# A change to a kernel

A Trainium2 kernel in raw Bass for eight cores. Each change is traced through the code before it is run; then its result is given, and at the end why.

## The inputs

The reference program's inputs, by name, type and shape, before any split over the cores:

~~~text
x: float32 [4, 512, 512]
ctx_1024: float32 [4, 512, 256]
g_xattn: float32 [2]
g_ffn: float32 [2]
L0_xattn_Wq: float32 [128, 256]
L0_xattn_bq: float32 [128]
L0_xattn_Wk: float32 [128, 256]
L0_xattn_bk: float32 [128]
L0_ffn_w_gate_up: float32 [4096, 512]
L0_ffn_w_down: float32 [512, 2048]
L1_xattn_Wq: float32 [512, 2048]
L1_xattn_Wk: float32 [256, 2048]
L1_xattn_Wv: float32 [256, 2048]
L1_xattn_Wo: float32 [2048, 512]
L1_xattn_gq: float32 [128]
L1_xattn_gk: float32 [128]
L1_ffn_gate_w: float32 [512, 8]
L1_ffn_w1: float32 [8, 512, 256]
L1_ffn_b1: float32 [8, 256]
L1_ffn_w2: float32 [8, 256, 512]
L1_ffn_b2: float32 [8, 512]
L1_ffn_shared_w1: float32 [512, 512]
L1_ffn_shared_b1: float32 [512]
L1_ffn_shared_w2: float32 [512, 512]
L1_ffn_shared_b2: float32 [512]
~~~

## The kernel

This version passes the check below. Parts that the changes do not touch are left out, as marked.

~~~python
from contextlib import ExitStack
import numpy as np
from concourse import mybir
F32 = mybir.dt.float32
F32R = mybir.dt.float32r
ALU = mybir.AluOpType
ACT = mybir.ActivationFunctionType
AX_X = mybir.AxisListType.X
CORES = 8
P = 128
B, S, D = 4, 512, 512
N = B * S // CORES
HALVES = S // N
T = N // P
SC = S // P
DC = D // P
CC = 256 // P
INTER = 2048
GCOLS = 256
IC = GCOLS // P
SWIGLU_GROUPS = INTER // GCOLS
H, HD = 16, 128
PAIRS = H // 2
QUADS = H // 4
E = 8
EXPERT_GROUPS = E + 2
EPS = 1e-5
TILE = 1024
COL_BQ, COL_BK, COL_GQ, COL_GK, COL_B1 = 4, 5, 6, 7, 8
NCOL = COL_B1 + EXPERT_GROUPS * IC
RAW_SLOTS, RING = 3, 4
WARM_UP, KEEP_WARM = 7, (6, 5)
SWIGLU_FILL = {
# ... lines 34 to 41 left out
SWIGLU_ORDER = []
# ... lines 43 to 45 left out
EVAC_ORDER = []
# ... lines 47 to 56 left out
HEAD_FILL = [[("V", 0, 0)], [("V", 0, 1), ("V", 0, 2)], [("V", 0, 3)], [("K", 0, t) for t in range(4)],
             [("V", 1, t) for t in range(4)]]
GAP_FILL = [("V", 2, t) for t in range(4)] + [("V", 3, t) for t in range(4)]
KV_TASKS = [x for x in sum(HEAD_FILL, []) + SWIGLU_ORDER + GAP_FILL if x[0] in ("K", "KT", "V")]
GAP_BANKS = [2, 3, 6, 7] + [2, 3, 6, 7, 3, 6, 7, 3]
KV_BANK = [0] + [2 + n % 2 for n in range(1, len(KV_TASKS) - len(GAP_BANKS))] + GAP_BANKS
OUT_FIRST = {h: [(h - 1, t) for t in range(T)] for h in range(1, H)}
for _h, _late in ((9, []), (10, []), (11, []), (12, []), (13, [(8, 1), (9, 1)]), (14, [(10, 1)]), (15, [(11, 1)])):
    OUT_FIRST[_h] = [(_h - 1, 0)] + _late
OUT_LAST = [(12, 1), (13, 1), (15, 0), (14, 1), (15, 1)]
OUT_ORDER = [x for h in range(1, H) for x in OUT_FIRST[h]] + OUT_LAST
QUERY_LEAD = 3
FIRST_RELEASES = {h: [("Wq", h // 2 + 1)] for h in range(1, 12, 2)}
SECOND_RELEASES = {h: [("Wo", h // 2 - 1)] for h in range(3, 10, 2)}
FIRST_RELEASES[14] = [("Wo", 4), ("Wq", 7)]
SECOND_RELEASES[15] = [("Wo", 5)]
ATTENTION_TILES = [("Wq", 1)] + [x for p in range(2, PAIRS) for x in (("Wq", p), ("Wo", p - 2))] + [
    ("Wo", PAIRS - 2), ("Wo", PAIRS - 1)]
EXPERT_TILES = [("w1", 0)] + [x for g in range(1, EXPERT_GROUPS) for x in (("w1", g), ("w2", g - 1))] + [
    ("w2", EXPERT_GROUPS - 1)]
LAST_PARTS = [(t, slice(0, D)) for t in range(T - 1)] + [(T - 1, slice(n * D // 2, (n + 1) * D // 2)) for n in range(2)]
SWIGLU_TILES = [(x[0], x[1]) for x in SWIGLU_ORDER if x[0] in "gud" or (x[0] in ("K", "V") and x[2] == 3)]
TILES = [("V", 0), ("K", 0), ("V", 1)] + SWIGLU_TILES + [("V", 2), ("Wq", 0), ("V", 3)] + ATTENTION_TILES + EXPERT_TILES
TILE_AT = {tile: i for i, tile in enumerate(TILES)}
LO_ON_VECTOR = [tile[0] in ("g", "d", "w2") or tile in (("V", 0), ("K", 1), ("K", 2), ("V", 2)) for tile in TILES]
def lo_count(i):
    return LO_ON_VECTOR[:i + 1].count(LO_ON_VECTOR[i])
def wo_count(h, t):
    return OUT_ORDER.index((h, t)) + 1
def kv_at(task):
    return KV_TASKS.index(task)
def kv_done(n):
    return KV_BANK[:n + 1].count(KV_BANK[n])
def kv_count(kind, task):
    return [x[0] for x in KV_TASKS[:kv_at(task) + 1]].count(kind)
def three(nc, out, a_hi, a_lo, b_hi, b_lo, first, last):
    nc.tensor.matmul(out, a_hi, b_hi, start=first, stop=False)
    nc.tensor.matmul(out, a_hi, b_lo, start=False, stop=False)
    return nc.tensor.matmul(out, a_lo, b_hi, start=False, stop=last)
def expert_parts(g):
    return LAST_PARTS if g == EXPERT_GROUPS - 1 else [(t, slice(0, D)) for t in range(T)]
def f32(ap):
    return ap.bitcast(F32)
def build(nc, x_in, ctx_in, wa_in, wkv_in, wb_in, wc_in, wd_in, cols_in, gate_in, b2_in, out):
    ctx = ExitStack()
    with ctx:
        def sb(name, shape, dt=F32):
            return ctx.enter_context(nc.sbuf_tensor(name, shape, dt))
        def sem(name):
            return ctx.enter_context(nc.semaphore(name))
        X = sb("X", [P, T, D])
        XN = sb("XN", [P, T, D])
        P32 = XN
        RAW = sb("RAW", [P, RAW_SLOTS, TILE])
        SQ = sb("SQ", [P, 512])
        IDENT = sb("IDENT", [P, P])
        COLS = sb("COLS", [P, NCOL])
        GATE_RAW = sb("GATE_RAW", [P, DC, E])
        B2_RAW = sb("B2_RAW", [E + 1, D])
        TRI = sb("TRI", [P, E, E])
        TG = sb("TG", [P, 4])
        GQK = sb("GQK", [P, 1])
        ONE = sb("ONE", [P, 2])
        WARM = sb("WARM", [P, 2])
        ST = sb("ST", [P, T, 6])
        MV = sb("MV", [P, T, 2])
        VE = sb("VE", [P, T])
        RSTD = sb("RSTD", [P, T])
        NHALF = sb("NHALF", [P, 4 * SC])
        NMAX = sb("NMAX", [P, SC])
        SUMS = sb("SUMS", [P, SC])
        RSUM = sb("RSUM", [P, SC])
        NB = sb("NB", [P, T])
        SSK = sb("SSK", [P, SC, 4])
        RK = sb("RK", [P, SC, 4])
        VQ = sb("VQ", [P, 2 * T])
        SQ_Q = sb("SQ_Q", [P, 2 * HD])
        RQ = sb("RQ", [P, 2, 2, T])
        XTh = sb("XTh", [P, DC, N], F32R)
        XTl = sb("XTl", [P, DC, N], F32R)
        W_hi = sb("W_hi", [P, RING, TILE], F32R)
        W_lo = sb("W_lo", [P, RING, TILE], F32R)
        CP = sb("CTX_OR_PROBS", [P, 2, TILE], F32R)
        QH = sb("HIDDEN_OR_QUERIES", [P, 2, 512], F32R)
        KT = sb("KT", [P, H * 2 * S], F32R)
        V012 = sb("V012", [P, 3, 2, SC, 512], F32R)
        with nc.sbuf_tensor("WORK", [P, 4096], F32) as WORK:
            pass
        V3 = sb("V3", [P, 2, SC, 512], F32R)
        PS = ctx.enter_context(nc.psum_tensor("PS", [P, 8, 512], F32))
# ... lines 147 to 149 left out
        def keys(h):
            return KT[:, 2 * S * h:2 * S * h + S], KT[:, 2 * S * h + S:2 * S * (h + 1)]
        def values(q):
            v = V012[:, q] if q < 3 else V3
            return v[:, 0], v[:, 1]
# ... lines 155 to 160 left out
        ln_stat, ln_mv, ln_ve, ln_rstd, ln_xn, ln_tr, ln_hi, ln_lo = (
            sem("ln_" + n) for n in ("stat", "mv", "ve", "rstd", "xn", "tr", "hi", "lo"))
        kv_mm = sem("kv_mm")
        kv_free = {bank: sem(f"kv_free{bank}") for bank in (0, 2, 3, 6, 7)}
        k_sum, k_eps, k_rms, k_norm, v_hi, kt_hi = (sem(n) for n in ("k_sum", "k_eps", "k_rms", "k_norm", "v_hi", "kt_hi"))
        a_qk_mm, a_qk_hi, a_qk_lo, a_e_mm, a_max, a_exp, a_rsum, a_nrm, a_t_mm, a_t_hi, a_t_lo, a_o_mm, a_acc = (
            sem("a_" + n) for n in ("qk_mm", "qk_hi", "qk_lo", "e_mm", "max", "exp", "rsum", "nrm", "t_mm", "t_hi", "t_lo",
                                    "o_mm", "acc"))
        g_mm, u_mm, silu, h32, h_hi, h_lo, d_mm, b_acc = (
            sem("b_" + n) for n in ("g_mm", "u_mm", "silu", "h32", "h_hi", "h_lo", "d_mm", "acc"))
        q_mm, q_cp, q_sq, qt_mm, q_hi, q_lo, vq, rq, s_mm, c_max, c_nb, c_exp, c_rsum, c_nrm, c_t_mm, c_t_hi, c_t_lo = (
            sem("c_" + n) for n in ("q_mm", "q_cp", "q_sq", "qt_mm", "q_hi", "q_lo", "vq", "rq", "s_mm", "max", "nb", "exp", "rsum", "nrm",
                                    "t_mm", "t_hi", "t_lo"))
        pv_mm, o_hi, o_lo, wo_mm, c_acc = (sem("c_" + n) for n in ("pv_mm", "o_hi", "o_lo", "wo_mm", "acc"))
        gate_ld, gate_hi, gate_lo, b2_hi, b2_lo, tri = (sem("d_" + n) for n in ("gate_ld", "gate_hi", "gate_lo", "b2_hi", "b2_lo", "tri"))
        lgt_mm, lgt, lg_mm, lg, gate_exp, gate_step, gates, gt_mm, gt_hi, gt_lo = (
            sem("d_" + n) for n in ("lgt_mm", "lgt", "lg_mm", "lg", "gate_exp", "gate_step", "gates", "gt_mm", "gt_hi", "gt_lo"))
        e1_mm, e32, e_hi, e_lo, e2_mm, d_acc, stored = (
            sem("d_" + n) for n in ("e1_mm", "e32", "e_hi", "e_lo", "e2_mm", "acc", "stored"))
        def tile_source(tile):
            kind, k = tile
            if kind in ("K", "V"):
                return wkv_in[k, "KV".index(kind)]
            if kind in ("g", "u", "d"):
                return wb_in[k, "gud".index(kind)]
            if kind in ("Wq", "Wo"):
                return wc_in[k, ("Wq", "Wo").index(kind)]
            return wd_in[k, ("w1", "w2").index(kind)]
        def tile_done(tile):
            kind, k = tile
            return {"K": (kv_mm, 0), "V": (kv_mm, 0), "g": (g_mm, k + 1), "u": (u_mm, k + 1), "d": (d_mm, T * (k + 1)),
                    "Wq": (q_mm, 2 * k + 2), "Wo": (wo_mm, max(wo_count(2 * k + j, t) for j in range(2) for t in range(T)) if kind == "Wo" else 0), "w1": (e1_mm, IC * (k + 1)),
                    "w2": (e2_mm, T * (k + 1))}[kind] if kind not in ("K", "V") else (kv_mm, kv_at((kind, k, 3)) + 1)
        def raw_of(i):
            slot = (i + 2) % RAW_SLOTS
            return slot, (i + 2) // RAW_SLOTS + (slot > 0)
        def parts(tile):
            slot = TILE_AT[tile] % RING
            return W_hi[:, slot, :], W_lo[:, slot, :]
        def wait_tile(pe, tile):
            i = TILE_AT[tile]
            pe.wait_ge(w_lo[LO_ON_VECTOR[i]], lo_count(i))
        def tile_hi(act, i):
            slot, loads = raw_of(i)
            act.wait_ge(raw_ld[slot], 16 * loads)
            if i >= RING:
                act.wait_ge(*tile_done(TILES[i - RING]))
            nc.scalar.activation(W_hi[:, i % RING, :], RAW[:, slot, :], ACT.Copy).then_inc(w_hi, 1)
        def tile_lo(eng, ops, i):
            eng.wait_ge(w_hi, i + 1)
            ops.tensor_tensor(W_lo[:, i % RING, :], RAW[:, raw_of(i)[0], :], f32(W_hi[:, i % RING, :]),
                              ALU.subtract).then_inc(w_lo[LO_ON_VECTOR[i]], 1)
        def lo_after(eng, ops, tile):
            i = TILE_AT[tile] + RING
            if i < len(TILES) and LO_ON_VECTOR[i] == (ops is nc.vector):
                tile_lo(eng, ops, i)
        def tile_after(act, tile):
            i = TILE_AT[tile] + RING
            if i < len(TILES):
                tile_hi(act, i)
        LN_BANKS = [[0, 1], [4, 5], [4, 5], [4, 5]]
        def ln_stats(dve, k, t):
            nc.vector.bn_stats(ST[:, t, :], X[:, t, :]).then_inc(ln_stat, 1)
            dve.wait_ge(ln_stat, T * k + t + 1)
            nc.vector.bn_aggr(MV[:, t, :], ST[:, t, :]).then_inc(ln_mv, 1)
        def ln_rsqrt(pool, k):
            for t in range(T):
                pool.wait_ge(ln_mv, T * k + t + 1)
                nc.gpsimd.tensor_scalar(VE[:, t:t + 1], MV[:, t, 1:2], EPS, None, ALU.add).then_inc(ln_ve, 1)
                pool.wait_ge(ln_ve, T * k + t + 1)
                nc.gpsimd.tensor_tensor(RSTD[:, t:t + 1], VE[:, t:t + 1], NHALF[:, 0:1], ALU.pow).then_inc(ln_rstd, 1)
        def ln_scale(dve, k, t):
            dve.wait_ge(ln_rstd, T * k + t + 1)
            nc.vector.tensor_scalar(XN[:, t, :], X[:, t, :], MV[:, t, 0:1], RSTD[:, t:t + 1], ALU.subtract,
                                    ALU.mult).then_inc(ln_xn, 1)
        def ln_transpose(pe, k, t):
            pe.wait_ge(ln_xn, T * k + t + 1)
            for c in range(DC):
                last = nc.tensor.transpose(PS[:, LN_BANKS[k][t], c * P:(c + 1) * P], XN[:, t, c * P:(c + 1) * P], IDENT[:, :])
            last.then_inc(ln_tr, 1)
        def ln_tile(k, t):
            rows = slice(t * P, (t + 1) * P)
            return PS[:, LN_BANKS[k][t], :].rearrange("p (c n) -> p c n", c=DC), XTh[:, :, rows], XTl[:, :, rows]
        def ln_hi_part(act, k, t):
            bank, hi, _ = ln_tile(k, t)
            act.wait_ge(ln_tr, T * k + t + 1)
            nc.scalar.activation(hi, bank, ACT.Copy).then_inc(ln_hi, 1)
        def ln_lo_part(dve, k, t):
            bank, hi, lo = ln_tile(k, t)
            dve.wait_ge(ln_hi, T * k + t + 1)
            nc.vector.tensor_tensor(lo, bank, f32(hi), ALU.subtract).then_inc(ln_lo, 1)
# ... lines 252 to 271 left out
        def kv_scalar(act, task):
            kind, q, t = task
            n = kv_at(task)
            act.wait_ge(kv_mm, n + 1)
            bank = PS[:, KV_BANK[n], :]
            if kind == "K":
                nc.scalar.activation(K32[:, t, :], bank, ACT.Copy).then_inc(kv_free[KV_BANK[n]], 1)
            elif kind == "KT":
                nc.scalar.activation(keys(4 * q + t)[0], bank, ACT.Copy, scale=GQK[:, 0:1]).then_inc(kt_hi, 1)
            else:
                nc.scalar.activation(values(q)[0][:, t, :], bank, ACT.Copy).then_inc(v_hi, 1)
        def kv_vector(dve, task):
            kind, q, t = task
            n = kv_at(task)
            bank = PS[:, KV_BANK[n], :]
            if kind == "K":
                dve.wait_ge(kv_free[KV_BANK[n]], kv_done(n))
                if q:
                    dve.wait_ge(k_rms, SC * (q - 1) + t + 1)
                if q or t:
                    dve.wait_ge(k_sum, SC * q + t)
                for h in range(4):
                    k = K32[:, t, h * HD:(h + 1) * HD]
                    last = nc.vector.scalar_tensor_tensor(SQ[:, h * HD:(h + 1) * HD], k, 1.0, k, ALU.mult, ALU.mult,
                                                          accum_out=SSK[:, t, h:h + 1])
                last.then_inc(k_sum, 1)
            elif kind == "KT":
                kh, kl = keys(4 * q + t)
                dve.wait_ge(kt_hi, kv_count("KT", task))
                nc.vector.scalar_tensor_tensor(kl, bank, GQK[:, 0:1], f32(kh), ALU.mult, ALU.subtract).then_inc(
                    kv_free[KV_BANK[n]], 1)
            else:
                vh, vl = values(q)
                dve.wait_ge(v_hi, kv_count("V", task))
                nc.vector.tensor_tensor(vl[:, t, :], bank, f32(vh[:, t, :]), ALU.subtract).then_inc(kv_free[KV_BANK[n]], 1)
        def k_scale(pool, q, t):
            n = SC * q + t + 1
            pool.wait_ge(k_sum, n)
            nc.gpsimd.tensor_scalar(SSK[:, t, :], SSK[:, t, :], HD * EPS, None, ALU.add).then_inc(k_eps, 1)
            pool.wait_ge(k_eps, n)
            nc.gpsimd.tensor_tensor(RK[:, t, :], SSK[:, t, :], NHALF[:, 0:4], ALU.pow).then_inc(k_rms, 1)
            pool.wait_ge(k_rms, n)
            k = K32[:, t, :].rearrange("p (h d) -> p h d", h=4)
            nc.gpsimd.tensor_tensor(k, k, RK[:, t, :].unsqueeze(2).to_broadcast([P, 4, HD]), ALU.mult).then_inc(k_norm, 1)
        AP32 = WORK[:, 0:2048].rearrange("p (t n) -> p t n", t=SC)
        APTh = KT[:, 8192:10240].rearrange("p (c m) -> p c m", c=SC)
        APTl = KT[:, 10240:12288].rearrange("p (c m) -> p c m", c=SC)
        QKh = KT[:, 12288:13312].rearrange("p (j n) -> p j n", j=2)
        QKl = KT[:, 13312:14336].rearrange("p (j n) -> p j n", j=2)
        WAh = KT[:, 14336:14848].rearrange("p (c n) -> p c n", c=CC)
        WAl = KT[:, 14848:15360].rearrange("p (c n) -> p c n", c=CC)
        SIL, H32 = WORK[:, 0:512], WORK[:, 512:1024]
        Hh, Hl = (QH[:, k, :].rearrange("p (i n) -> p i n", i=IC) for k in range(2))
        Qh, Ql = (QH[:, k, :].rearrange("p (h n) -> p h n", h=2) for k in range(2))
        def head_parts(h):
            at = 2 * S * h
            return KT[:, at:at + N], KT[:, at + N:at + 2 * N]
        EH = [[KT[:, 2048 * s + 512 * k:2048 * s + 512 * (k + 1)].rearrange("p (i n) -> p i n", i=IC) for k in range(2)]
              for s in range(2)]
        E32 = [XN[:, t, :] for t in range(T)]
        GWh, GWl = (KT[:, 4096 + 32 * k:4096 + 32 * (k + 1)].rearrange("p (c e) -> p c e", c=DC) for k in range(2))
        B2h, B2l = (KT[0:E + 1, 5120 + 512 * k:5120 + 512 * (k + 1)] for k in range(2))
        GTh, GTl = (KT[0:E + 1, 6144 + N * k:6144 + N * (k + 1)] for k in range(2))
        def expert_bank(g, n):
            return E2_BANK[g % 2] + n if n < T else E2_BANK[1 - g % 2]
        BIAS = [COLS[:, COL_BQ:COL_BQ + 1], COLS[:, COL_BK:COL_BK + 1]]
        A_QK_BANK = [2, 3]
        GATE_BANK, UP_BANK = [6, 4], [7, 5]
        Q_BANK, O_BANK, S_BANK, T_BANK = 2, 3, 4, 6
        LG_BANK, GT_BANK, E1_BANK, E2_BANK = 0, 1, [2, 3], [4, 6]
        Q32 = SQ
        LOG = SQ[:, 0:16].rearrange("p (t e) -> p t e", t=T)
        RANK = SQ[:, 16:32].rearrange("p (t e) -> p t e", t=T)
        GATES = SQ[:, 32:50].rearrange("p (t e) -> p t e", t=T)
        GS = SQ[:, 50:66].rearrange("p (t e) -> p t e", t=T)
        LGT = XN[0:E, 1, 0:N]
        LMAX, GSUM = SQ[:, 66:68], SQ[:, 68:70]
        CMP, CEQ = (SQ[:, 192 + 128 * k:320 + 128 * k].rearrange("p (t e j) -> p t e j", t=T, e=E) for k in range(2))
        with nc.Block() as block:
            @block.sync
            def _(sp):
# ... lines 353 to 373 left out
            def _(pool):
# ... lines 375 to 385 left out
                def tile_after(tile):
                    lo_after(pool, nc.gpsimd, tile)
                def query_rms(p):
                    pool.wait_ge(q_sq, T * (p + 1))
                    nc.gpsimd.tensor_scalar(VQ[:, :], VQ[:, :], HD * EPS, None, ALU.add).then_inc(vq, 1)
                    pool.wait_ge(vq, p + 1)
                    if p >= 2:
                        pool.wait_ge(c_exp, T * 2 * (p - 1))
                    nc.gpsimd.tensor_tensor(RQ[:, p % 2].rearrange("p h t -> p (h t)"), VQ[:, :], NHALF[:, 0:2 * T],
                                            ALU.pow).then_inc(rq, 1)
                ln_rsqrt(pool, 0)
                for i in range(RING):
# ... lines 398 to 427 left out
            def _(act):
                for c in range(CC):
                    act.wait_ge(ctx_ld[c], 16)
                    nc.scalar.activation(CTh[:, c, :], RAW[:, 0, c * S:(c + 1) * S], ACT.Copy).then_inc(ctx_hi, 1)
                act.wait_ge(cols_ld, 16)
                nc.scalar.activation(TG[:, :], COLS[:, 0:4], ACT.Tanh).then_inc(tanh_done, 1)
                tile_hi(act, 0)
                for j in range(2):
                    act.wait_ge(a_qk_mm, j + 1)
                    nc.scalar.activation(QKh[:, j, :], PS[:, A_QK_BANK[j], :], ACT.Identity, bias=BIAS[j]).then_inc(a_qk_hi, 1)
                kv_scalar(act, HEAD_FILL[0][0])
                tile_hi(act, 1)
                for t in range(SC):
                    act.wait_ge(a_max, t + 1)
                    nc.scalar.activation(AP32[:, t, :], PS[:, 4 + t, :], ACT.Exp, bias=NMAX[:, t:t + 1],
                                         accum_out=SUMS[:, t:t + 1]).then_inc(a_exp, 1)
                for t in range(T):
                    ln_hi_part(act, 0, t)
                for task in HEAD_FILL[1]:
                    kv_scalar(act, task)
                for c in range(SC):
                    act.wait_ge(a_t_mm, c + 1)
                    nc.scalar.activation(APTh[:, c, :], PS[:, 4 + c, :], ACT.Copy).then_inc(a_t_hi, 1)
                for task in HEAD_FILL[2]:
                    kv_scalar(act, task)
# ... lines 453 to 460 left out
                tile_after(act, ("K", 0))
                for task in HEAD_FILL[4][1:]:
                    kv_scalar(act, task)
                nc.scalar.activation(WARM[:, 0:1], ONE[:, 0:1], ACT.Silu).then_inc(warm, 1)
                tile_after(act, ("V", 1))
                def hidden_hi(g):
                    act.wait_ge(h32, g + 1)
                    if g:
                        act.wait_ge(d_mm, T * g)
                    nc.scalar.activation(QH[:, 0, :], H32, ACT.Copy).then_inc(h_hi, 1)
                for block_ in EVAC_ORDER:
                    kind, g = block_[:2]
                    if kind == "split":
                        tile_after(act, g)
                    elif kind == "g":
                        act.wait_ge(g_mm, g + 1)
                        if g:
                            act.wait_ge(h32, g)
                        nc.scalar.activation(SIL, PS[:, GATE_BANK[g % 2], :], ACT.Silu).then_inc(silu, 1)
                    elif kind == "u":
                        if g == 0:
                            hidden_hi(0)
                    elif kind == "d":
                        if g + 1 < SWIGLU_GROUPS:
                            hidden_hi(g + 1)
                    else:
                        kv_scalar(act, block_)
                def copy_queries(p, t):
                    act.wait_ge(q_mm, T * p + t + 1)
                    if p:
                        act.wait_ge(q_sq, T * (p - 1) + t + 1)
                    pair = slice(t * 2 * HD, (t + 1) * 2 * HD)
                    nc.scalar.activation(Q32[:, pair], PS[:, Q_BANK, pair], ACT.Copy).then_inc(q_cp, 1)
                def split_queries(p):
                    act.wait_ge(qt_mm, p + 1)
                    if p:
                        act.wait_ge(s_mm, T * 2 * p)
                    nc.scalar.activation(QH[:, 0, :], PS[:, Q_BANK, :], ACT.Copy).then_inc(q_hi, 1)
                def exps(h, t):
                    if h and t == 0:
                        act.wait_ge(c_t_mm, 2 * h)
                    act.wait_ge(c_nb, T * h + t + 1)
                    nc.scalar.activation(P32[:, t, :], PS[:, S_BANK + t, :], ACT.Exp, bias=NB[:, t:t + 1],
                                         scale=RQ[:, h // 2 % 2, h % 2, t:t + 1],
                                         accum_out=SUMS[:, t:t + 1]).then_inc(c_exp, 1)
                def head_hi(h):
                    act.wait_ge(pv_mm, h + 1)
                    nc.scalar.activation(head_parts(h)[0], PS[:, O_BANK, 0:N], ACT.Copy).then_inc(o_hi, 1)
                for task in GAP_FILL[:3]:
                    kv_scalar(act, task)
                for t in range(T):
                    ln_hi_part(act, 2, t)
                kv_scalar(act, GAP_FILL[3])
                tile_after(act, ("V", 2))
                for t in range(T):
                    copy_queries(0, t)
                    kv_scalar(act, GAP_FILL[4 + t])
                split_queries(0)
                act.wait_ge(warm, 1)
                nc.scalar.activation(WARM[:, 0:1], ONE[:, 0:1], ACT.Exp).then_inc(warm, 1)
                kv_scalar(act, GAP_FILL[6])
                tile_after(act, ("Wq", 0))
                exps(0, 0)
                exps(0, 1)
                kv_scalar(act, GAP_FILL[7])
                copy_queries(1, 0)
                tile_after(act, ("V", 3))
                for h in range(H):
                    if h:
                        head_hi(h - 1)
                    for j in range(2):
                        act.wait_ge(c_t_mm, 2 * h + j + 1)
                        if h and j == 0:
                            act.wait_ge(pv_mm, h)
                        nc.scalar.activation(CP[:, 0, 512 * j:512 * (j + 1)], PS[:, T_BANK + j, :], ACT.Copy).then_inc(c_t_hi, 1)
                    for tile in FIRST_RELEASES.get(h, []):
                        tile_after(act, tile)
                    if h == 0:
                        copy_queries(1, 1)
                    if h + 1 < H:
                        exps(h + 1, 0)
                    if 0 < h < H - QUERY_LEAD and h % 2 == 0:
                        copy_queries((h + QUERY_LEAD) // 2, 1)
                    if h + 1 < H:
                        exps(h + 1, 1)
                    if h + QUERY_LEAD < H and h % 2:
                        copy_queries((h + QUERY_LEAD) // 2, 0)
                    for tile in SECOND_RELEASES.get(h, []):
                        tile_after(act, tile)
                    if h % 2 == 0 and h + 2 < H:
                        split_queries(h // 2 + 1)
                    if h == 8:
                        act.wait_ge(gate_ld, 32)
                        act.wait_ge(s_mm, T * 7)
                        nc.scalar.activation(GWh, GATE_RAW[:, :, :], ACT.Copy).then_inc(gate_hi, 1)
                        nc.scalar.activation(B2h, B2_RAW[:, :], ACT.Copy).then_inc(b2_hi, 1)
                head_hi(H - 1)
                act.wait_ge(warm, 2)
                nc.scalar.activation(WARM[:, 0:1], ONE[:, 0:1], ACT.Gelu).then_inc(warm, 1)
                tile_after(act, ("Wo", PAIRS - 2))
                def expert_hi(g):
                    act.wait_ge(e32, IC * (g + 1))
                    if g >= 2:
                        act.wait_ge(e2_mm, T * (g - 1))
                    nc.scalar.activation(EH[g % 2][0].rearrange("p i n -> p (i n)"), E32[g % 2], ACT.Copy).then_inc(e_hi, 1)
                for t in range(T):
                    ln_hi_part(act, 3, t)
                tile_after(act, ("Wo", PAIRS - 1))
                act.wait_ge(lgt_mm, 1)
                nc.scalar.activation(LGT, PS[0:E, GT_BANK, 0:N], ACT.Copy).then_inc(lgt, 1)
                for g in range(EXPERT_GROUPS):
                    if g >= 2:
                        act.wait_ge(e_lo, g - 1)
                    for i in range(IC):
# ... lines 575 to 578 left out
                        nc.scalar.activation(E32[g % 2][:, i * N:(i + 1) * N], PS[:, E1_BANK[g % 2], i * N:(i + 1) * N], ACT.Gelu,
                                             bias=COLS[:, b1:b1 + 1]).then_inc(e32, 1)
                    expert_hi(g)
                    tile_after(act, ("w1", g))
                    if g == 1:
                        act.wait_ge(lg, 1)
                        nc.scalar.activation(LOG, LOG, ACT.Exp).then_inc(gate_exp, 1)
                    if g == 3:
                        act.wait_ge(gt_mm, 1)
                        nc.scalar.activation(GTh, PS[0:E + 1, GT_BANK, 0:N], ACT.Copy).then_inc(gt_hi, 1)
                    if g:
                        tile_after(act, ("w2", g - 1))
            @block.vector
            def _(dve):
# ... lines 593 to 595 left out
                nc.vector.tensor_tensor(WAl.rearrange("p c n -> p (c n)"), RAW[:, 1, 0:512],
                                        f32(WAh.rearrange("p c n -> p (c n)")), ALU.subtract).then_inc(wa_lo, 1)
                for c in range(CC):
                    dve.wait_ge(ctx_hi, c + 1)
                    nc.vector.tensor_tensor(CTl[:, c, :], RAW[:, 0, c * S:(c + 1) * S], f32(CTh[:, c, :]),
                                            ALU.subtract).then_inc(ctx_lo, 1)
                dve.wait_ge(x_ld, 16)
                for t in range(T):
# ... lines 604 to 606 left out
                nc.vector.tensor_scalar(GQK[:, :], COLS[:, COL_GQ:COL_GQ + 1], COLS[:, COL_GK:COL_GK + 1], float(np.sqrt(HD)),
                                        ALU.mult, ALU.mult).then_inc(gqk_done, 1)
                for j in range(2):
                    dve.wait_ge(a_qk_hi, j + 1)
                    nc.vector.scalar_tensor_tensor(QKl[:, j, :], PS[:, A_QK_BANK[j], :], BIAS[j], f32(QKh[:, j, :]),
                                                   ALU.add, ALU.subtract).then_inc(a_qk_lo, 1)
                for t in range(T):
                    ln_scale(dve, 0, t)
                kv_vector(dve, HEAD_FILL[0][0])
                for t in range(SC):
                    dve.wait_ge(a_e_mm, t + 1)
                    nc.vector.tensor_reduce(NMAX[:, t:t + 1], PS[:, 4 + t, :], AX_X, ALU.max, negate=True).then_inc(a_max, 1)
                for t in range(SC):
                    dve.wait_ge(a_exp, t + 1)
                    nc.vector.reciprocal(RSUM[:, t:t + 1], SUMS[:, t:t + 1]).then_inc(a_rsum, 1)
                    dve.wait_ge(a_rsum, t + 1)
                    nc.vector.tensor_scalar(AP32[:, t, :], AP32[:, t, :], RSUM[:, t:t + 1], None, ALU.mult).then_inc(a_nrm, 1)
                for t in range(T):
                    ln_lo_part(dve, 0, t)
                for task in HEAD_FILL[1]:
                    kv_vector(dve, task)
                for c in range(SC):
                    dve.wait_ge(a_t_hi, c + 1)
                    nc.vector.tensor_tensor(APTl[:, c, :], PS[:, 4 + c, :], f32(APTh[:, c, :]), ALU.subtract).then_inc(a_t_lo, 1)
                for task in HEAD_FILL[2]:
                    kv_vector(dve, task)
                tile_lo(dve, nc.vector, 3)
                lo_after(dve, nc.vector, ("V", 0))
                def residual(t, done, value, gate, acc):
                    dve.wait_ge(done, value)
                    nc.vector.scalar_tensor_tensor(X[:, t, :], PS[:, t, :], TG[:, gate:gate + 1], X[:, t, :], ALU.mult,
                                                   ALU.add).then_inc(acc, 1)
                dve.wait_ge(tanh_done, 1)
                for t in range(T):
# ... lines 641 to 648 left out
                    ln_lo_part(dve, 1, t)
                for task in HEAD_FILL[4][:2]:
                    kv_vector(dve, task)
                lo_after(dve, nc.vector, ("K", 0))
                for task in HEAD_FILL[3][2:] + HEAD_FILL[4][2:]:
                    kv_vector(dve, task)
                lo_after(dve, nc.vector, ("V", 1))
                def hidden_lo(g):
                    dve.wait_ge(h_hi, g + 1)
                    nc.vector.tensor_tensor(QH[:, 1, :], H32, f32(QH[:, 0, :]), ALU.subtract).then_inc(h_lo, 1)
                late_keys = [("KT", QUADS - 1, j) for j in (2, 3)]
                for block_ in EVAC_ORDER:
                    kind, g = block_[:2]
                    if block_ in late_keys:
                        continue
                    if kind == "split":
                        lo_after(dve, nc.vector, g)
                    elif kind == "u":
                        dve.wait_ge(silu, g + 1)
                        dve.wait_ge(u_mm, g + 1)
                        if g:
                            dve.wait_ge(h_lo, g)
                        nc.vector.tensor_tensor(H32, SIL, PS[:, UP_BANK[g % 2], :], ALU.mult).then_inc(h32, 1)
                        if g == 0:
                            hidden_lo(0)
                    elif kind == "d":
                        if g + 1 < SWIGLU_GROUPS:
                            hidden_lo(g + 1)
                    elif kind in ("K", "KT"):
                        kv_vector(dve, block_)
                for t in range(T):
                    residual(t, d_mm, T * (SWIGLU_GROUPS - 1) + t + 1, 1, b_acc)
# ... lines 681 to 684 left out
                    ln_scale(dve, 2, t)
                for task in GAP_FILL[:2]:
                    kv_vector(dve, task)
                for t in range(T):
                    ln_lo_part(dve, 2, t)
                for task in GAP_FILL[2:4]:
                    kv_vector(dve, task)
                def query_sums(p, t):
                    n = T * p + t
                    dve.wait_ge(q_cp, n + 1)
                    if p and t == 0:
                        dve.wait_ge(rq, p)
                    if n:
                        dve.wait_ge(q_sq, n)
                    for j in range(2):
                        q = Q32[:, (2 * t + j) * HD:(2 * t + j + 1) * HD]
                        last = nc.vector.scalar_tensor_tensor(SQ_Q[:, j * HD:(j + 1) * HD], q, 1.0, q, ALU.mult, ALU.mult,
                                                              accum_out=VQ[:, j * T + t:j * T + t + 1])
                    last.then_inc(q_sq, 1)
                def queries_lo(p):
                    dve.wait_ge(q_hi, p + 1)
                    nc.vector.tensor_tensor(QH[:, 1, :], PS[:, Q_BANK, :], f32(QH[:, 0, :]), ALU.subtract).then_inc(q_lo, 1)
                def maximum(h, t):
                    n = T * h + t + 1
                    dve.wait_ge(s_mm, n)
                    nc.vector.tensor_reduce(NMAX[:, t:t + 1], PS[:, S_BANK + t, :], AX_X, ALU.max, negate=True).then_inc(c_max, 1)
                    dve.wait_ge(c_max, n)
                    if t == 0:
                        dve.wait_ge(rq, h // 2 + 1)
                    if h:
                        dve.wait_ge(c_exp, n - T)
                    nc.vector.tensor_scalar(NB[:, t:t + 1], NMAX[:, t:t + 1], RQ[:, h // 2 % 2, h % 2, t:t + 1], None,
                                            ALU.mult).then_inc(c_nb, 1)
                def normalise(h):
                    for t in range(T):
                        n = T * h + t + 1
                        dve.wait_ge(c_exp, n)
                        nc.vector.reciprocal(RSUM[:, t:t + 1], SUMS[:, t:t + 1]).then_inc(c_rsum, 1)
                        dve.wait_ge(c_rsum, n)
                        nc.vector.tensor_scalar(P32[:, t, :], P32[:, t, :], RSUM[:, t:t + 1], None, ALU.mult).then_inc(c_nrm, 1)
                def probs_lo(h, j):
                    half = slice(512 * j, 512 * (j + 1))
                    dve.wait_ge(c_t_hi, 2 * h + j + 1)
                    nc.vector.tensor_tensor(CP[:, 1, half], PS[:, T_BANK + j, :], f32(CP[:, 0, half]),
                                            ALU.subtract).then_inc(c_t_lo, 1)
                def head_lo(h):
                    dve.wait_ge(o_hi, h + 1)
                    hi, lo = head_parts(h)
                    nc.vector.tensor_tensor(lo, PS[:, O_BANK, 0:N], f32(hi), ALU.subtract).then_inc(o_lo, 1)
                query_sums(0, 0)
                kv_vector(dve, GAP_FILL[4])
# ... lines 736 to 744 left out
                for h in range(H):
# ... lines 746 to 758 left out
                    if h == 8:
                        dve.wait_ge(gate_hi, 1)
                        nc.vector.tensor_tensor(GWl, GATE_RAW[:, :, :], f32(GWh), ALU.subtract).then_inc(gate_lo, 1)
                        dve.wait_ge(b2_hi, 1)
                        nc.vector.tensor_tensor(B2l, B2_RAW[:, :], f32(B2h), ALU.subtract).then_inc(b2_lo, 1)
                head_lo(H - 1)
                for t in range(T):
# ... lines 766 to 775 left out
                def step(ins):
                    steps[0] += 1
                    ins.then_inc(gate_step, 1)
                    dve.wait_ge(gate_step, steps[0])
# ... lines 780 to 793 left out
                def gate_weights():
                    dve.wait_ge(gate_exp, 1)
                    rows = [P, T, E]
                    step(nc.vector.tensor_tensor(RANK, LOG, RANK, ALU.mult))
                    step(nc.vector.tensor_reduce(GSUM, RANK, AX_X, ALU.add))
                    step(nc.vector.reciprocal(LMAX, GSUM))
                    nc.vector.memset(GATES[:, :, E:E + 1], 1.0)
                    step(nc.vector.tensor_tensor(GATES[:, :, 0:E], RANK, LMAX.unsqueeze(2).to_broadcast(rows), ALU.mult))
                    step(nc.vector.tensor_scalar(GS, GATES[:, :, 0:E], TG[:, 3:4], None, ALU.mult))
                    nc.vector.tensor_copy(GSUM, LMAX).then_inc(gates, 1)
                def expert_lo(g):
                    dve.wait_ge(e_hi, g + 1)
                    nc.vector.tensor_tensor(EH[g % 2][1].rearrange("p i n -> p (i n)"), E32[g % 2],
                                            f32(EH[g % 2][0].rearrange("p i n -> p (i n)")), ALU.subtract).then_inc(e_lo, 1)
                def add_expert(g):
                    for n, (t, part) in enumerate(expert_parts(g)):
                        dve.wait_ge(e2_mm, T * g + n + 1)
                        if g:
                            dve.wait_ge(d_acc, T * (g - 1) + t + 1)
                        gate = TG[:, 3:4] if g in (0, EXPERT_GROUPS - 1) else GS[:, t, g - 1:g]
                        nc.vector.scalar_tensor_tensor(X[:, t, part], PS[:, expert_bank(g, n), part], gate, X[:, t, part],
                                                       ALU.mult, ALU.add).then_inc(d_acc, 1)
# ... lines 816 to 830 left out
            def _(pe):
                def keep_warm(products, bank):
                    for _ in range(products):
                        nc.tensor.matmul(PS[:, bank, 0:P], IDENT[:, :], IDENT[:, :], start=True, stop=True)
# ... lines 835 to 848 left out
                for t in range(SC):
                    rows = slice(t * P, (t + 1) * P)
                    three(nc, PS[:, 4 + t, :], QKh[:, 0, rows], QKl[:, 0, rows], QKh[:, 1, :], QKl[:, 1, :], True,
                          True).then_inc(a_e_mm, 1)
                pe.wait_ge(kv_free[0], 1)
                for t in range(T):
                    ln_transpose(pe, 0, t)
# ... lines 856 to 864 left out
                for t in range(T):
                    pe.wait_ge(ln_lo, T)
                    rows = slice(t * P, (t + 1) * P)
                    for c in range(DC):
# ... lines 869 to 877 left out
                for task in HEAD_FILL[4]:
                    kv_tensor(pe, task)
                pe.wait_ge(ln_lo, T * 2)
                pe.wait_ge(a_acc, T)
                for block_ in SWIGLU_ORDER:
# ... lines 883 to 888 left out
                    if kind == "d":
                        pe.wait_ge(h_lo, g + 1)
                        for t in range(T):
                            rows = slice(t * P, (t + 1) * P)
                            for i in range(IC):
                                last = three(nc, PS[:, t, :], Hh[:, i, rows], Hl[:, i, rows], wh[:, i * D:(i + 1) * D],
                                             wl[:, i * D:(i + 1) * D], g == 0 and i == 0, g == SWIGLU_GROUPS - 1 and i == IC - 1)
                            last.then_inc(d_mm, 1)
                        continue
                    if g >= 2:
                        pe.wait_ge(silu if kind == "g" else h32, g - 1)
                    bank = (GATE_BANK if kind == "g" else UP_BANK)[g % 2]
                    for i in range(IC):
                        for c in range(DC):
                            w = slice(c * GCOLS + i * P, c * GCOLS + (i + 1) * P)
                            last = three(nc, PS[:, bank, i * N:(i + 1) * N], wh[:, w], wl[:, w], XTh[:, c, :], XTl[:, c, :],
                                         c == 0, c == DC - 1)
                    last.then_inc(g_mm if kind == "g" else u_mm, 1)
                def queries(p, t):
                    if t:
                        pe.wait_ge(q_cp, T * p + t)
                    elif p:
                        pe.wait_ge(q_lo, p)
                    wait_tile(pe, ("Wq", p))
                    wh, wl = parts(("Wq", p))
                    rows = slice(t * P, (t + 1) * P)
                    for c in range(DC):
                        w = slice(c * 2 * HD, (c + 1) * 2 * HD)
                        last = three(nc, PS[:, Q_BANK, t * 2 * HD:(t + 1) * 2 * HD], XTh[:, c, rows], XTl[:, c, rows], wh[:, w],
                                     wl[:, w], c == 0, c == DC - 1)
                    last.then_inc(q_mm, 1)
                def queries_t(p):
                    pe.wait_ge(q_cp, T * (p + 1))
                    for j in range(2):
                        for t in range(T):
                            last = nc.tensor.transpose(PS[:, Q_BANK, j * N + t * P:j * N + (t + 1) * P],
                                                       Q32[:, (2 * t + j) * HD:(2 * t + j + 1) * HD], IDENT[:, :])
                    last.then_inc(qt_mm, 1)
                def scores(h):
                    kh, kl = keys(h)
                    pe.wait_ge(q_lo, h // 2 + 1)
                    for t in range(T):
                        if h:
                            pe.wait_ge(c_exp, T * (h - 1) + t + 1)
                        rows = slice(t * P, (t + 1) * P)
                        three(nc, PS[:, S_BANK + t, :], Qh[:, h % 2, rows], Ql[:, h % 2, rows], kh, kl, True, True).then_inc(s_mm, 1)
                def probs_t(h):
                    for j in range(2):
                        if h:
                            pe.wait_ge(c_t_lo, 2 * (h - 1) + j + 1)
                        for c in range(2):
                            for t in range(T):
                                if j == 0:
                                    pe.wait_ge(c_nrm, T * h + t + 1)
                                last = nc.tensor.transpose(PS[:, T_BANK + j, c * N + t * P:c * N + (t + 1) * P],
                                                           P32[:, t, (2 * j + c) * P:(2 * j + c + 1) * P], IDENT[:, :])
                        last.then_inc(c_t_mm, 1)
                def heads_out(h):
                    vh, vl = values(h // 4)
                    d = slice(h % 4 * HD, (h % 4 + 1) * HD)
                    if h:
                        pe.wait_ge(o_lo, h)
                    else:
                        pe.wait_ge(kv_free[O_BANK], KV_BANK.count(O_BANK))
                    for c in range(SC):
                        pe.wait_ge(c_t_lo, 2 * h + c // 2 + 1)
                        last = three(nc, PS[:, O_BANK, 0:N], vh[:, c, d], vl[:, c, d], PTh[:, c, :], PTl[:, c, :], c == 0,
                                     c == SC - 1)
                    last.then_inc(pv_mm, 1)
                def out_product(h, t):
                    wait_tile(pe, ("Wo", h // 2))
                    wh, wl = parts(("Wo", h // 2))
                    w = slice(h % 2 * D, (h % 2 + 1) * D)
                    pe.wait_ge(o_lo, h + 1)
                    rows = slice(t * P, (t + 1) * P)
                    hi, lo = head_parts(h)
                    three(nc, PS[:, t, :], hi[:, rows], lo[:, rows], wh[:, w], wl[:, w], h == 0, h == H - 1).then_inc(wo_mm, 1)
# ... lines 966 to 969 left out
                kv_tensor(pe, GAP_FILL[3])
                pe.wait_ge(kv_free[Q_BANK], KV_BANK.count(Q_BANK))
                for t in range(T):
                    pe.wait_ge(ln_lo, T * 2 + t + 1)
                    queries(0, t)
                    kv_tensor(pe, GAP_FILL[4 + t])
# ... lines 976 to 980 left out
                for bank in (T_BANK, T_BANK + 1):
                    pe.wait_ge(kv_free[bank], KV_BANK.count(bank))
                pe.wait_ge(b_acc, T)
                for h in range(H):
# ... lines 985 to 996 left out
                def expert_in(g):
                    wait_tile(pe, ("w1", g))
                    if g >= 2:
                        pe.wait_ge(e32, IC * (g - 1))
                    wh, wl = parts(("w1", g))
                    for i in range(IC):
                        for c in range(DC):
                            w = slice(c * GCOLS + i * P, c * GCOLS + (i + 1) * P)
                            last = three(nc, PS[:, E1_BANK[g % 2], i * N:(i + 1) * N], wh[:, w], wl[:, w], XTh[:, c, :],
                                         XTl[:, c, :], c == 0, c == DC - 1)
                        last.then_inc(e1_mm, 1)
# ... lines 1008 to 1057 left out
    def chunks(w, n):
        return w.reshape(n, P, -1).transpose(1, 0, 2).reshape(P, -1)
# ... lines 1060 to 1084 left out
def kernel(**inputs):
    import concourse.bacc as bacc
    from concourse.bass_utils import run_bass_kernel_spmd
    nc = bacc.Bacc("TRN2", target_bir_lowering=False, num_devices=CORES)
    cores = layout(inputs)
    args = [nc.dram_tensor(k, v.shape, mybir.dt.from_np(v.dtype), kind="ExternalInput").ap() for k, v in cores[0].items()]
    out = nc.dram_tensor("out", (N, D), F32, kind="ExternalOutput").ap()
    build(nc, *args, out)
    results = run_bass_kernel_spmd(nc, cores, core_ids=list(range(CORES))).results
    return np.concatenate([r["out"] for r in results]).reshape(B, S, D)
~~~

## The check

Each version is built for the chip and then run in the instruction-level simulator with its race detector on. The run must end, and the outputs must be finite and agree with the reference within bounds. A version can fail by a data race, a semaphore race, a deadlock, NaN or inf, wrong values, a read of memory that it has not written, or a refusal by the build. The simulator fills memory that was never written with NaN and refuses most reads of bytes that still belong to an earlier tile. The race detector takes semaphore waits and drains, with what follows from them, as order. Queue order serves between TensorE's matmuls and transposes, except in the row-tile case below; on another engine it does not order a compute instruction's write after an earlier compute instruction's read, whatever the distance. It also counts as data races, when nothing orders them, two engines on one PSUM bank and 32-partition quadrant, reads included; two matmuls from different row tiles of one tiling mode into one bank and quadrant; and two Pool instructions in which different Q7 cores both read or both write the same 16 partitions, the cores being counted from each operand's start partition. A wait on an engine's compute instruction covers its earlier compute instructions. Most reads of SBUF or PSUM bytes last written under another tensor's name are refused, padding included.

## Change 1, to the kernel above

~~~diff
--- before.py
+++ after.py
@@ -130,7 +130,6 @@
         SSK = sb("SSK", [P, SC, 4])
         RK = sb("RK", [P, SC, 4])
         VQ = sb("VQ", [P, 2 * T])
-        SQ_Q = sb("SQ_Q", [P, 2 * HD])
         RQ = sb("RQ", [P, 2, 2, T])
         XTh = sb("XTh", [P, DC, N], F32R)
         XTl = sb("XTl", [P, DC, N], F32R)
@@ -168,8 +167,8 @@
                                     "o_mm", "acc"))
         g_mm, u_mm, silu, h32, h_hi, h_lo, d_mm, b_acc = (
             sem("b_" + n) for n in ("g_mm", "u_mm", "silu", "h32", "h_hi", "h_lo", "d_mm", "acc"))
-        q_mm, q_cp, q_sq, qt_mm, q_hi, q_lo, vq, rq, s_mm, c_max, c_nb, c_exp, c_rsum, c_nrm, c_t_mm, c_t_hi, c_t_lo = (
-            sem("c_" + n) for n in ("q_mm", "q_cp", "q_sq", "qt_mm", "q_hi", "q_lo", "vq", "rq", "s_mm", "max", "nb", "exp", "rsum", "nrm",
+        q_mm, q_cp, q_pow, q_sq, qt_mm, q_hi, q_lo, vq, rq, s_mm, c_max, c_nb, c_exp, c_rsum, c_nrm, c_t_mm, c_t_hi, c_t_lo = (
+            sem("c_" + n) for n in ("q_mm", "q_cp", "q_pow", "q_sq", "qt_mm", "q_hi", "q_lo", "vq", "rq", "s_mm", "max", "nb", "exp", "rsum", "nrm",
                                     "t_mm", "t_hi", "t_lo"))
         pv_mm, o_hi, o_lo, wo_mm, c_acc = (sem("c_" + n) for n in ("pv_mm", "o_hi", "o_lo", "wo_mm", "acc"))
         gate_ld, gate_hi, gate_lo, b2_hi, b2_lo, tri = (sem("d_" + n) for n in ("gate_ld", "gate_hi", "gate_lo", "b2_hi", "b2_lo", "tri"))
@@ -340,6 +339,8 @@
         Q_BANK, O_BANK, S_BANK, T_BANK = 2, 3, 4, 6
         LG_BANK, GT_BANK, E1_BANK, E2_BANK = 0, 1, [2, 3], [4, 6]
         Q32 = SQ
+        def query_powers(p, t):
+            return PS[:, O_BANK, 2 * HD:4 * HD] if p else PS[:, S_BANK + t, 0:2 * HD]
         LOG = SQ[:, 0:16].rearrange("p (t e) -> p t e", t=T)
         RANK = SQ[:, 16:32].rearrange("p (t e) -> p t e", t=T)
         GATES = SQ[:, 32:50].rearrange("p (t e) -> p t e", t=T)
@@ -488,19 +489,25 @@
                 def copy_queries(p, t):
                     act.wait_ge(q_mm, T * p + t + 1)
                     if p:
-                        act.wait_ge(q_sq, T * (p - 1) + t + 1)
+                        act.wait_ge(qt_mm, p)
                     pair = slice(t * 2 * HD, (t + 1) * 2 * HD)
                     nc.scalar.activation(Q32[:, pair], PS[:, Q_BANK, pair], ACT.Copy).then_inc(q_cp, 1)
+                    act.wait_ge(q_cp, T * p + t + 1)
+                    if p == 0:
+                        act.wait_ge(ln_lo, T * 2 + t + 1)
+                    else:
+                        act.wait_ge(q_sq, T * p + t)
+                        if p == 1 and t == 0:
+                            act.wait_ge(kv_free[O_BANK], KV_BANK.count(O_BANK))
+                    nc.scalar.activation(query_powers(p, t), Q32[:, pair], ACT.Square).then_inc(q_pow, 1)
                 def split_queries(p):
                     act.wait_ge(qt_mm, p + 1)
                     if p:
                         act.wait_ge(s_mm, T * 2 * p)
                     nc.scalar.activation(QH[:, 0, :], PS[:, Q_BANK, :], ACT.Copy).then_inc(q_hi, 1)
                 def exps(h, t):
-                    if h and t == 0:
-                        act.wait_ge(c_t_mm, 2 * h)
                     act.wait_ge(c_nb, T * h + t + 1)
-                    nc.scalar.activation(P32[:, t, :], PS[:, S_BANK + t, :], ACT.Exp, bias=NB[:, t:t + 1],
+                    nc.scalar.activation(PS[:, S_BANK + t, :], PS[:, S_BANK + t, :], ACT.Exp, bias=NB[:, t:t + 1],
                                          scale=RQ[:, h // 2 % 2, h % 2, t:t + 1],
                                          accum_out=SUMS[:, t:t + 1]).then_inc(c_exp, 1)
                 def head_hi(h):
@@ -691,16 +698,11 @@
                     kv_vector(dve, task)
                 def query_sums(p, t):
                     n = T * p + t
-                    dve.wait_ge(q_cp, n + 1)
+                    dve.wait_ge(q_pow, n + 1)
                     if p and t == 0:
                         dve.wait_ge(rq, p)
-                    if n:
-                        dve.wait_ge(q_sq, n)
-                    for j in range(2):
-                        q = Q32[:, (2 * t + j) * HD:(2 * t + j + 1) * HD]
-                        last = nc.vector.scalar_tensor_tensor(SQ_Q[:, j * HD:(j + 1) * HD], q, 1.0, q, ALU.mult, ALU.mult,
-                                                              accum_out=VQ[:, j * T + t:j * T + t + 1])
-                    last.then_inc(q_sq, 1)
+                    nc.vector.tensor_reduce(VQ.rearrange("p (j t) -> p t j", j=2)[:, t, :],
+                                            query_powers(p, t).rearrange("p (j d) -> p j d", j=2), AX_X, ALU.add).then_inc(q_sq, 1)
                 def queries_lo(p):
                     dve.wait_ge(q_hi, p + 1)
                     nc.vector.tensor_tensor(QH[:, 1, :], PS[:, Q_BANK, :], f32(QH[:, 0, :]), ALU.subtract).then_inc(q_lo, 1)
@@ -721,7 +723,9 @@
                         dve.wait_ge(c_exp, n)
                         nc.vector.reciprocal(RSUM[:, t:t + 1], SUMS[:, t:t + 1]).then_inc(c_rsum, 1)
                         dve.wait_ge(c_rsum, n)
-                        nc.vector.tensor_scalar(P32[:, t, :], P32[:, t, :], RSUM[:, t:t + 1], None, ALU.mult).then_inc(c_nrm, 1)
+                        if h and t == 0:
+                            dve.wait_ge(c_t_mm, 2 * h)
+                        nc.vector.tensor_scalar(P32[:, t, :], PS[:, S_BANK + t, :], RSUM[:, t:t + 1], None, ALU.mult).then_inc(c_nrm, 1)
                 def probs_lo(h, j):
                     half = slice(512 * j, 512 * (j + 1))
                     dve.wait_ge(c_t_hi, 2 * h + j + 1)
@@ -927,9 +931,11 @@
                 def scores(h):
                     kh, kl = keys(h)
                     pe.wait_ge(q_lo, h // 2 + 1)
+                    if h == 0:
+                        pe.wait_ge(q_sq, T)
                     for t in range(T):
                         if h:
-                            pe.wait_ge(c_exp, T * (h - 1) + t + 1)
+                            pe.wait_ge(c_nrm, T * (h - 1) + t + 1)
                         rows = slice(t * P, (t + 1) * P)
                         three(nc, PS[:, S_BANK + t, :], Qh[:, h % 2, rows], Ql[:, h % 2, rows], kh, kl, True, True).then_inc(s_mm, 1)
                 def probs_t(h):
~~~

### Trace

1. The diff, in order.
 - `SQ_Q` is deleted (SBUF), and semaphore `q_pow` is added.
 - `query_powers(p, t)` is added: bank 4+t, columns 0:256, for p=0; bank 3 (`O_BANK`), columns 256:512, for p≥1.
 - `copy_queries`: the `q_sq` wait becomes `qt_mm`; a Scalar `Square` from `Q32` to PSUM is added with its own waits.
 - `exps`: the `c_t_mm` wait goes; the output moves from `P32` to the score bank, in place.
 - `query_sums`: two Vector ops become one `tensor_reduce` from PSUM into `VQ`.
 - `normalise`: reads the score bank, writes `P32`, and gains a `c_t_mm` wait.
 - `scores`: waits `q_sq` at h=0, and `c_nrm` instead of `c_exp`.

2. Operand legality. `Square` reads SBUF and writes fp32 PSUM. `exps` reads and writes fp32 PSUM on ScalarE. `tensor_reduce` takes one PSUM input [P,2,128] and gives [P,2]. `normalise` has one PSUM tensor plus an SBUF scalar. The Trainium skill's PSUM page allows ScalarE and VectorE fp32 access, and at most one PSUM tensor input for VectorE. `VQ` viewed as (j t)->t j at t gives elements t and T+t, the old `j * T + t` columns. No refusal here.

3. Score banks 4 and 5. For head h and tile t: PE increments `s_mm`; `maximum` reads and gives `c_nb`; `exps` waits `c_nb` and rewrites the bank; `normalise` waits `c_exp`, reads, and increments `c_nrm`; `scores(h+1)` waits `c_nrm` of T*h+t+1. For h=0 and t=1, c_nb=2, c_exp=2, c_nrm=2, and `scores(1)` at t=1 waits 2. For h=15 nothing follows in `scores`; `probs_t(15)` waits c_nrm 31 and 32 ahead of the later transposes. PE, Vector and Scalar take turns on the bank, so it is clean.

4. Does removing `c_t_mm` from `exps` expose `SUMS` or `P32`? `exps(1,0)` needs c_nb 3, hence s_mm 3, hence c_nrm 1, which follows the reciprocal that read `SUMS`. `P32` is now written by `normalise(1)`, which waits c_t_mm 2, the last transpose of head 0. t=1 follows that same wait. `RSUM` is rewritten after c_exp 3, itself after c_nrm 1. All three close.

5. Would `scores(h+1)` on `c_nrm` deadlock? `normalise(h)` needs c_exp of h and c_t_mm 2h, neither of which needs `scores(h+1)`. It would cycle only if Vector queued `maximum(h+1)` ahead of `normalise(h)`; lines 746 to 758 are left out, so that is not decided. The printed dependencies form no cycle.

6. `Q32` reuse. `copy_queries(p, t)` overwrites a pair read by PE transposes and by the earlier `Square`. `qt_mm` ≥ p covers the transposes. For the `Square` on the same queue: `Square(p-1,1)` waits q_sq T*(p-1)+1 when p-1≥1, so `Square(p-1,0)` has ended. For p=1, `exps(0,0)` needs s_mm 1, which follows `scores(0)`'s q_sq 2, so both p=0 squares have ended. `Square(p-1,1)` ends before copy (p,1), because `Square(p,0)` waits q_sq T*p. Closed. Each `Square` reads after `q_cp` T*p+t+1, its own copy.

7. p=0 squares in banks 4 and 5. `ln_lo` T*2+t+1 says Vector has finished reading bank 4+t from the third layer norm. `scores(0)` waits q_sq 2, so PE overwrites only after both sums. The bank used by `keep_warm` nearby is in left-out lines; no claim is made about it.

8. p≥1 squares in bank 3. That bank also serves `heads_out` (PE, columns 0:256), `head_hi` (Scalar read) and `head_lo` (Vector read). Disjoint columns do not help: the Trainium skill's PSUM page states that two engines on one bank and quadrant at once collide whichever columns they touch, reads included. So every `Square` and every sum in bank 3 needs an order against those three.

9. First trip, `Square(1,0)` before the loop: it waits for the full `kv_free[3]`, so the V products are drained. `heads_out(0)` waits c_t_lo 1, which follows c_t_hi 1, queued on Scalar after this `Square`. PE against this `Square` closes. Vector's `query_sums(1,0)` sits in left-out lines.

10. Middle trip, h=5 (odd), p=4, t=0. Scalar's printed order is: `head_hi(4)`, c_t_hi 11 and 12, FIRST_RELEASES, `exps(6,0)`, `exps(6,1)`, `copy_queries(4, 0)` with its `Square` into bank 3, `tile_after`, and then at h=6 `head_hi(5)`, which reads bank 3.
 Question: what puts Vector's `query_sums(4,0)` read of bank 3 before or after `head_hi(5)`? The sum waits q_pow 9, so it starts only after the `Square`. `head_hi(5)` waits only `pv_mm` 6. `heads_out(5)` waits o_lo 5 and c_t_lo up to 12. Scalar does not wait q_sq 9 before `head_hi(5)`; its next `q_sq` wait is in copy (4,1), queued after `head_hi(5)`.

11. Could `pv_mm` 6 carry the sum? Only if Vector queued `query_sums(4,0)` before `probs_lo(5,1)`, the producer of c_t_lo 12. That sum depends on a `Square` that follows `exps(6,1)`, so it would hold head 5's low split until head 6's exponentials were done. The Vector loop is left out, so this is not excluded, but a sum after `probs_lo(5,1)` is the order that Scalar's queue suggests. Then Scalar's read in `head_hi(5)` and Vector's read of the powers are unordered on bank 3.

12. PE on the same trip. `heads_out(5)` is released by c_t_lo 11 and 12, from c_t_hi issued before the `Square`. If PE issues `queries(4,0)` before `heads_out(5)`, then `q_mm` 9 does not cover `heads_out(5)`, and its writes to bank 3 may meet `Square(4,0)`. If PE issues it after, the `Square` is safe from PE, but `heads_out(5)` can then signal pv_mm 6 before the sum, and step 10's pair remains unless step 11's unlikely order holds. Lines 985 to 996 decide whether PE's pair appears.

13. Last and even trips. At h=12, p=7, t=1, the `Square` precedes `exps(13,1)`, whose `c_nb` wait may order the sum if Vector queues it earlier. The odd trips h=1 to 11 have no such later `exps`. The last odd `Square`, at h=11 for p=7, is followed by `head_hi(11)` in the same way.

14. Weighing. The score-bank rewrite, `Q32`, `VQ`, `P32` and `SUMS` close on quoted waits. The bank 3 scratch area lacks an explicit wait between the new Vector read and `head_hi`, and also between `Square` and `heads_out` under one PE order. Only a particular hidden queue order would supply both. A PSUM bank conflict reported as a data race is the expected first failure; a deadlock through the hidden Vector order is less likely.

Verdict before the run: it fails with a data race (chance of passing: 20 in 100).

### Result

The version failed with a data race.

~~~text
PsumBankConflict: PSUM bank conflict (core 0): PE WRITE(PS) and the earlier Activation WRITE(PS) both use PSUM bank 3, partitions 0-31, and nothing orders them: the earlier instruction is Activation instruction #135 and engine PE is only synchronized with Activation instructions through #134.
Prior Instruction I-780 : ACT Activation wait:S[c_q_sq]>=3 out=[dt.float32@PS_set+1792:[[4096, 128], [1, 256]]] in=[dt.float32@SQ_set+256:[[512, 128], [1, 256]], 0, 1, 0] func=ActivationFunctionType.Square  update:S[c_q_pow]++1
Current Instruction I-3369 :  PE Matmult wait:S[c_t_lo]>=1 out=[dt.float32@PS_set+1536:[[4096, 128], [1, 256]]] in=[dt.float32r@CTX_OR_PROBS_set:[[2048, 128], [1, 256]], dt.float32r@V012_set:[[12288, 128], [1, 128]]] start_tensor_calc=True stop_tensor_calc=False tile_size=(128, 128) tile_position=(0, 0) 
~~~

## Trying a fix

The earlier write in bank 3 is a `Square`: offset 1792 is 3*512+256, and its wait `c_q_sq` 3 is T*p+t for p=1, t=1. The current PE write at 1536 is `heads_out(0)`, waiting `c_t_lo` 1. On Scalar, `copy_queries(1, 1)` follows both `c_t_hi` increments of head 0, and those suffice for `c_t_lo` 1. So PE is ordered only through Activation #134, not #135. The added line `return PS[:, O_BANK, 2 * HD:4 * HD] if p` set it off; step 9 cleared only `Square(1,0)`. All later pairs share the slip, also towards `head_hi`. A repair must keep PE, Scalar and Vector apart. The pair's own columns in `Q_BANK` are dead after `q_cp`; `queries` and `queries_t` then need `q_sq`. Bank 3 would need waits around every head output.

~~~diff
--- before.py
+++ after.py
@@ -341,5 +341,5 @@
         Q32 = SQ
         def query_powers(p, t):
-            return PS[:, O_BANK, 2 * HD:4 * HD] if p else PS[:, S_BANK + t, 0:2 * HD]
+            return PS[:, Q_BANK, t * 2 * HD:(t + 1) * 2 * HD] if p else PS[:, S_BANK + t, 0:2 * HD]
         LOG = SQ[:, 0:16].rearrange("p (t e) -> p t e", t=T)
         RANK = SQ[:, 16:32].rearrange("p (t e) -> p t e", t=T)
@@ -498,6 +498,4 @@
                     else:
                         act.wait_ge(q_sq, T * p + t)
-                        if p == 1 and t == 0:
-                            act.wait_ge(kv_free[O_BANK], KV_BANK.count(O_BANK))
                     nc.scalar.activation(query_powers(p, t), Q32[:, pair], ACT.Square).then_inc(q_pow, 1)
                 def split_queries(p):
@@ -911,5 +909,5 @@
                 def queries(p, t):
                     if t:
-                        pe.wait_ge(q_cp, T * p + t)
+                        pe.wait_ge(q_sq if p else q_cp, T * p + t)
                     elif p:
                         pe.wait_ge(q_lo, p)
@@ -923,5 +921,5 @@
                     last.then_inc(q_mm, 1)
                 def queries_t(p):
-                    pe.wait_ge(q_cp, T * (p + 1))
+                    pe.wait_ge(q_sq if p else q_cp, T * (p + 1))
                     for j in range(2):
                         for t in range(T):
~~~

For p of 1 and up, bank 2 passes in turn from `queries` to copy and `Square`, to the sum, then through `q_sq` back to PE. `queries(p, 0)` still waits `q_lo`, so the previous pair's split has ended, and bank 3 serves only head outputs. The new risk is a deadlock: PE now waits for Vector's sums, whose places in the left-out loop are unknown. They likely follow Scalar's copies closely, so passing is more likely than not. Chance of passing: 76 in 100.

The patched version passed the check.

The pass confirms that powers in `Q_BANK` cure the fault and that the feared deadlock does not occur; the patched version was not run on a chip. The change is kept. For p of 1 and up, `queries(p, 1)` and `queries_t(p)` now wait for the preceding sum.

"So PE is ordered only through Activation #134": the copy of (1, 1) stands between head 0's second `c_t_hi` increment and the `Square`, so `c_t_lo` 1 alone does not reach #134; another PE wait does, likely the `q_cp` 4 of `queries_t(1)`, whose place is in left-out lines. "also towards `head_hi`": the pair is the Vector sum, not the `Square`. "All later pairs" rests on left-out PE order. "every head output": no `Square` follows h=12. "only head outputs": `GAP_BANKS` and `E1_BANK` use bank 3 too.

## Why change 1 failed

The rule is the check's: two engines on one PSUM bank and quadrant must be ordered, even at disjoint columns. The Trainium skill's PSUM page agrees and measures such collisions on trn2, so an overlap on a chip would raise the collision error and could lose data (not run). Before the change the squares went to `SQ_Q` in SBUF, outside that rule.

The trace in hindsight. Step 8 decided it. Step 12 gave the kind of conflict, conditionally, for h=5; step 9 passed over the second `Square` of the first pair.

False words: step 11, "Only if Vector queued `query_sums(4,0)` before `probs_lo(5,1)`": `heads_out(5)` also waits o_lo 5, from `head_lo(4)`, another possible carrier. Step 5, "only if Vector queued": PE queuing `scores(h+1)` ahead of `probs_t(h-1)` would cycle too. Step 12, "unless step 11's unlikely order holds": with `queries(4,0)` after `heads_out(5)`, that order would hang, because the sum's `Square` needs q_mm 9, which would follow `heads_out(5)`, which needs c_t_lo 12. Step 8, "against those three", is too wide: a `Square` and `head_hi` are both on Scalar, and a sum and `head_lo` are both on Vector, so the two-engine rule does not concern those pairs.

Steps 5, 7, 9, 11, 12 and 13 rested in part on left-out lines. Step 10's pair was not reported. The patched version has no powers in bank 3, so neither pair arises there; it keeps the `c_nrm` wait and ends, so the cycle that step 5 left open is not there.

To carry over. When scratch data moves into spare columns of a PSUM bank, every access needs an order against every other engine's use of that bank and quadrant, checked at each call site, loop trips with their own `if` included.
